# A change to a kernel

A Trainium2 kernel in Tile for eight cores. Each change is traced through the code before it is run; then its result is given, and at the end why.

## The inputs

From the reference program:

~~~python
kernel_name = 'mk_conv_preact_d2_conv_nhwc32_3b29c3'
_drawn_inputs = setup_float32
def setup_float32(seed: int = 0):
    np.random.seed(seed)
    _w = jnp.asarray
    def _rec_inputs():
        import jax
        import jax.numpy as jnp
        _gk = jax.random.key(0)
        x = -7.109e-05 + 0.9999 * jax.random.normal(jax.random.fold_in(_gk, 1), (8, 512, 512, 32), jnp.float32)
        return x
    x = _rec_inputs()
    def _L0_conv_setup():
        import jax, jax.numpy as jnp
        import numpy as np
        B, H, Wd, C = (8, 512, 512, 32)
        MODES = 32
        key = jax.random.key(0)
        k1, k2 = jax.random.split(key)
        x = jax.random.normal(k1, (B, H, Wd, C), dtype=jnp.float32)
        scale = (2.0 / (C + C)) ** 0.5
        W = jax.random.normal(k2, (MODES, MODES, C, C), dtype=jnp.float32) * scale
        return {'x': x, 'W': W}
    _L0_conv_all = _L0_conv_setup()
    _L0_conv_in = {k: v for k, v in _L0_conv_all.items() if k in ('W', )}
    del _L0_conv_all
    def _L1_conv_setup():
        import jax, jax.numpy as jnp
        import numpy as np
        from jax import lax
        K = 5
        PAD = K - 1
        PAD_L = PAD // 2
        PAD_R = PAD - PAD_L
        def _mvcnn_down(inputs, w, b):
            kernel = jnp.transpose(w[:, :, 0, :], (1, 0, 2))
            def conv_row(x):
                return lax.conv_general_dilated(x, kernel, window_strides=(1,), padding=[(PAD_L, PAD_R)], dimension_numbers=('NWC', 'WIO', 'NWC'))
            rows = jnp.transpose(inputs, (1, 0, 2, 3))
            def step(carry, row):
                x = row + carry
                r = jax.nn.relu(conv_row(x) + b)
                return (r, r)
            init = jnp.zeros_like(rows[0])
            _, out_rows = lax.scan(step, init, rows)
            return jnp.transpose(out_rows, (1, 0, 2, 3))
        key = jax.random.key(0)
        k1, k2 = jax.random.split(key)
        B, H, W, C = (16, 256, 256, 32)
        inputs = jax.random.normal(k1, (B, H, W, C), dtype=jnp.float32)
        w = jax.random.normal(k2, (C, K, 1, C), dtype=jnp.float32) * 0.05
        b = jnp.zeros((C,), dtype=jnp.float32)
        return {'inputs': inputs, 'w': w, 'b': b}
    _L1_conv_all = _L1_conv_setup()
    _L1_conv_in = {k: v for k, v in _L1_conv_all.items() if k in ('w', 'b', )}
    del _L1_conv_all
    return {
        "x": x,
        "L0_conv_W": _L0_conv_in["W"],
        "L1_conv_w": _L1_conv_in["w"],
        "L1_conv_b": _L1_conv_in["b"],
    }
def setup_float32(seed=0):
    import zlib
    import numpy as np
    out = dict(_drawn_inputs(seed))
    spreads = {'L1_conv_b': (0.0, 0.1)}
    factors = {}
    for name, (base, spread) in spreads.items():
        noise = np.random.default_rng([zlib.crc32(name.encode()), seed]).standard_normal(out[name].shape)
        drawn = base * np.exp(spread * noise) if base else spread * noise
        out[name] = jnp.asarray(drawn.astype(out[name].dtype))
    for name, factor in factors.items():
        out[name] = (out[name] * factor).astype(out[name].dtype)
    return out
def setup_inputs():
    return {k: jnp.asarray(v).astype(jnp.bfloat16) for k, v in setup_float32(0).items()}
~~~

## The kernel

This version passes the check below.

~~~python
import numpy as np
import ml_dtypes
from concourse import mybir
import concourse.bass as bass
from concourse.libnrt import logical_to_physical_core_id, get_dma_mask_from_physical
BF = mybir.dt.bfloat16
FP = mybir.dt.float32
ALU = mybir.AluOpType
ACTF = mybir.ActivationFunctionType
ET = mybir.EngineType
H = 512
N = 512 * 512
CR = 4
NCH = H // CR
RING = 4
SLOTS = 5
ND = 4
TB = 8
DEPTH = 2
EPS = 1e-5
def input_shard_spec():
    return {
        "x": (("core_a", "core_b", "hbm"), None, None, None),
        "L0_conv_W": (("core_a", "core_b", "hbm"), None, None, None),
    }
def _consts():
    b16 = ml_dtypes.bfloat16
    k = np.arange(32)
    t = np.arange(512)
    ang = 2 * np.pi * ((t[:, None] * k[None, :]) % 512) / 512.0
    cos, sin = np.cos(ang), np.sin(ang)
    F = np.stack([cos, -sin], -1).reshape(4, 128, 64).transpose(1, 0, 2)
    Gre = np.stack([cos, -sin], -1)
    Gim = np.stack([sin, cos], -1)
    G = np.stack([Gre, Gim], 1).reshape(4, 128, 2, 64).transpose(1, 0, 2, 3)
    a = np.where(k == 0, 1.0, 2.0) / N
    Rt = np.concatenate([(cos * a).T, (sin * a).T], 0)
    Rt = Rt.reshape(64, 64, 2, 4).transpose(0, 2, 1, 3)
    E = np.stack([cos, -sin], -1).reshape(512, 64).T
    E2 = np.zeros((128, 2, 512))
    E2[:64, 0] = E
    E2[64:, 1] = E
    I = np.eye(128)
    c = np.arange(128) % 32
    D = (c[:, None] == c[None, :]).astype(float)
    A = (c[:, None] // 2 == c[None, :] // 2).astype(np.float32) / (2.0 * N)
    J = np.zeros((128, 64))
    J[2 * k + 1, 2 * k] = -1.0
    J[2 * k, 2 * k + 1] = 1.0
    cb = lambda v: np.ascontiguousarray(v.reshape(v.shape[0], -1)).astype(b16)
    keep = np.concatenate([cb(E2), cb(I)], 1)
    return keep, np.concatenate([cb(F), cb(G), cb(D), cb(J)], 1), cb(Rt), A
def kernel(tc, ins, outs):
    nc = tc.nc
    x, W, cw, cbias = ins["x"], ins["L0_conv_W"], ins["L1_conv_w"], ins["L1_conv_b"]
    out = outs[0]
    PE, ACT, DVE, SP, g = nc.tensor, nc.scalar, nc.vector, nc.sync, nc.gpsimd
    ost = nc.alloc_sbuf_tensor("ost", [128, RING, 512], BF)
    rcv = nc.alloc_sbuf_tensor("rcv", [128, SLOTS, 7, 512], BF)
    ready = nc.alloc_semaphore("ready")
    sent = [nc.alloc_semaphore(f"sent{i}") for i in range(RING)]
    arrive = [nc.alloc_semaphore(f"arrive{i}") for i in range(SLOTS)]
    credit = [nc.alloc_semaphore(f"credit{i}") for i in range(SLOTS)]
    csent = nc.alloc_semaphore("csent")
    stored = nc.alloc_semaphore("stored")
    dsem = tc.alloc_semaphore("dsem", fresh=True)
    keep_np, big_np, rt_np, f32_np = _consts()
    keep_d = nc.inline_tensor(keep_np, "ckeep")
    big_d = nc.inline_tensor(big_np, "cbig")
    rt_d = nc.inline_tensor(rt_np, "crt")
    f32_d = nc.inline_tensor(f32_np, "cf32")
    import contextlib
    with contextlib.ExitStack() as st:
        cpool = st.enter_context(tc.sbuf_pool(name="const", bufs=1))
        xpool = st.enter_context(tc.sbuf_pool(name="x", bufs=1))
        keep = cpool.tile([128, keep_np.shape[1]], BF, name="keep")
        E2 = keep[:, 0:1024].rearrange("p (a b) -> p a b", a=2)
        I = keep[:, 1024:1152]
        ones_t = cpool.tile([128, 128], BF, name="ones")
        ones = ones_t[:]
        W3 = cpool.tile([128, 3, 128], BF, name="W3")
        kapD = cpool.tile([128, 128], BF, name="kapD")
        bb = cpool.tile([128, 1], BF, name="bb")
        bf = cpool.tile([128, 1], FP, name="bf")
        sm = [cpool.tile([128, 8], FP, name=f"sm{i}") for i in range(4)]
        sct = cpool.tile([128, 24], FP, name="sct")
        sc = [sct[:, i:i + 1] for i in range(24)]
        S2 = cpool.tile([128, 128], BF, name="S2")
        hib = cpool.tile([128, 1], BF, name="hib")
        uL = [cpool.tile([128, 76], BF, name=f"uL{i}") for i in range(2)]
        uR = [cpool.tile([128, 76], BF, name=f"uR{i}") for i in range(2)]
        ptmp = tc.sbuf_pool(name="tmpc", bufs=1)
        xt = {}
        xv = x[0].rearrange("(hc h) w c -> hc h (w c)", h=128)
        for wc in range(4):
            for hc in range(4):
                xt[hc, wc] = xpool.tile([128, 4096], BF, name=f"x{hc}_{wc}")
        tp_ = ptmp.__enter__()
        big = tp_.tile([128, big_np.shape[1]], BF, name="big")
        Rt = tp_.tile([64, 2, 64, 4], BF, name="Rt")
        Agg = tp_.tile([128, 128], FP, name="Agg")
        F = big[:, 0:256].rearrange("p (a b) -> p a b", a=4)
        G = big[:, 256:768].rearrange("p (a r b) -> p a r b", a=4, r=2)
        D = big[:, 768:896]
        J = big[:, 896:960]
        wq = W3[:].rearrange("p a b -> p (a b)")[:, 0:160]
        M3 = tp_.tile([128, 3, 128], BF, name="M3")
        def load(wc, hc):
            SP.dma_start(out=xt[hc, wc][:], in_=xv[hc, :, wc * 4096:(wc + 1) * 4096])
        pW = tc.sbuf_pool(name="pW", bufs=1, side="right")
        Wsb = pW.__enter__().tile([128, 8, 1024], BF, name="Wsb")
        pb = tc.sbuf_pool(name="pb", bufs=1)
        pbp = pb.__enter__()
        XB = pbp.tile([128, 8, 32, 4, 2], BF, name="XB")
        pa = tc.sbuf_pool(name="pa", bufs=1)
        pap = pa.__enter__()
        wmine = pap.tile([128, 1024], BF, name="wmine")
        SP.dma_start(out=big[:], in_=big_d[:, :])
        for wc in range(4):
            for hc in range(4):
                load(wc, hc)
        pman = tc.manual_schedule(engines={ET.Pool})
        pman.__enter__()
        for k in range(4):
            g.dma_start(out=wq[32 * k:32 * k + 32, :], in_=cw.rearrange("i k o c -> i (k o c)"))
            g.dma_start(out=bb[32 * k:32 * k + 32, :], in_=cbias.rearrange("(c o) -> c o", o=1))
        for k in range(4):
            g.dma_start(out=wmine[32 * k:32 * k + 32, :].rearrange("c (x d) -> c x d", d=32), in_=W[k].rearrange("x c d -> c x d"))
        g.dma_start(out=Agg[:], in_=f32_d[:, :])
        g.dma_start(out=Rt[:].rearrange("p a b c -> p (a b c)"), in_=rt_d[:, :])
        g.dma_start(out=keep[:], in_=keep_d[:, :])
        with tc.collective(replica_groups=[list(range(8))], shared_outs=[Wsb[:]], sems=1) as cc:
            (recv,) = cc.sems
            g.keepalive_nop([g.lower_ap(xt[3, 3][:])])
            cc.remote_dma_broadcast_einops(Wsb[:], wmine[:], remote_sem=recv, repeat="R p f -> S p R f")
            cc.wait_inc(recv, 16, acquire=[Wsb[:]])
        def mask_for(s, d):
            m = get_dma_mask_from_physical(s, d)
            bits = [i for i in range(16) if m >> i & 1]
            k = (s * 4) % len(bits)
            return sum(1 << b for b in (bits + bits)[k:k + ND])
        with tc.tile_critical(name="comm", done={(dsem, 1): [ost[:], rcv[:]]}) as section:
            g.sem_inc(dsem, 1)
            for arm in g.switch_core_id(n=128):
                rank = arm.logical % 8
                chip0 = arm.logical - rank
                if rank == 0:
                    for k in range(NCH - SLOTS):
                        g.wait_ge(stored, k + 1)
                        for r in range(1, 8):
                            d = logical_to_physical_core_id(chip0 + r)
                            m = get_dma_mask_from_physical(arm.pa.phys, d)
                            g.remote_sem_update(remote_sem=credit[k % SLOTS], local_sem=csent, pid=d % 8, routing_id=arm.pa.rid, dma_engine_mask=m & -m)
                    g.wait_ge(csent, (NCH - SLOTS) * 7)
                else:
                    d = logical_to_physical_core_id(chip0)
                    m = mask_for(arm.pa.phys, d)
                    for k in range(NCH):
                        g.wait_ge(ready, k + 1)
                        if k >= SLOTS:
                            g.wait_ge(credit[k % SLOTS], k // SLOTS)
                        g.remote_dma(rcv[:, k % SLOTS, rank - 1, :], ost[:, k % RING, :], remote_sem=arrive[k % SLOTS], local_sem=sent[k % RING],
                                     pid=d % 8, routing_id=arm.pa.rid, dma_engine_mask=m)
                    for i in range(RING):
                        g.wait_ge(sent[i], ((NCH - 1 - i) // RING + 1) * ND)
        pman.__exit__(None, None, None)
        za = ACT.partition_id() >> 4
        zs = SP.partition_id() >> 4
        pid = SP.partition_id()
        st.enter_context(tc.manual_schedule(engines={ET.PE, ET.Activation, ET.DVE}))
        def grp(name, i):
            e = str(i.ins.engine)
            other = {"EngineType.Activation": "EngineType.DVE", "EngineType.DVE": "EngineType.Activation"}[e]
            tc.declare_no_dep(i.ins, group=name + other, reason="disjoint parts")
            tc.add_to_no_dep_group(name + e, i.ins)
        DVE.memset(ones, 1.0)
        for i in range(4):
            DVE.memset(sm[i][:], 0.0)
        for t in uL + uR:
            DVE.memset(t[:], 0.0)
        eps = sc[23]
        DVE.memset(eps, EPS)
        DVE.memset(XB[:].rearrange("p a b c d -> p (a b c d)"), 0.0)
        def build_m3():
            DVE.memset(M3[:].rearrange("p a b -> p (a b)"), 0.0)
            DVE.tensor_copy(out=bf[:], in_=bb[:])
            for s in (-1, 0, 1):
                for ri in range(4):
                    for ro in range(4):
                        k = 4 * s + ri - ro + 2
                        if 0 <= k < 5:
                            DVE.tensor_copy(out=M3[32 * ri:32 * ri + 32, s + 1, 32 * ro:32 * ro + 32], in_=wq[32 * ri:32 * ri + 32, 32 * k:32 * k + 32])
        psX = tc.psum_pool(name="psX", bufs=1)
        ppx = psX.__enter__()
        X = ppx.tile([128, 8, 64], FP, name="X")
        SS = ppx.tile([128, 2], FP, name="st")
        psA = tc.psum_pool(name="psA", bufs=1)
        pp = psA.__enter__()
        state = {"ss": True, "x": True}
        def squares(wc, hc):
            res = []
            for qt in range(4):
                s = pap.tile([128, 1024], BF, name="sq", bufs=3)
                src = xt[hc, wc][:, qt * 1024:(qt + 1) * 1024]
                if qt == 1 or (qt == 3 and hc % 2):
                    ACT.activation(s[:], src, ACTF.Square)
                else:
                    DVE.tensor_tensor(out=s[:], in0=src, in1=src, op=ALU.mult)
                res.append(s)
                if qt < 3:
                    continue
            return res
        def ssmm(s):
            for j in range(8):
                PE.matmul(SS[:, 0:1], lhsT=s[:, j * 128:(j + 1) * 128], rhs=ones[:, 0:1], start=state["ss"], stop=True, skip_group_check=True)
                state["ss"] = False
        def stage2(wc, Z):
            PE.matmul(SS[0:32, 1:2], lhsT=Z[:, 0, 0, :], rhs=ones[:, 0:1], start=False, stop=True, skip_group_check=True)
            for gg in range(8):
                for ri in range(2):
                    PE.matmul(X[:, gg, :], lhsT=Z[:, ri, 4 * gg:4 * gg + 4, :].rearrange("p a b -> p (a b)"), rhs=G[:, wc, ri, :],
                              start=state["x"], stop=True, skip_group_check=True)
                    state["x"] = False
        pendz = None
        for wc in range(4):
            zt = [pp.tile([128, 8, 64], FP, name="z", bufs=6) for _ in range(4)]
            for hc in range(4):
                def zmm(c0):
                    for c in range(c0, c0 + 8):
                        PE.matmul(zt[c // 8][:, c % 8, :], lhsT=xt[hc, wc][:, c::32], rhs=F[:, hc, :], start=(hc == 0 and c % 8 == 0), stop=True, skip_group_check=True)
                def sq(qt):
                    s = pap.tile([128, 1024], BF, name="sq", bufs=3)
                    src = xt[hc, wc][:, qt * 1024:(qt + 1) * 1024]
                    if qt == 1 or (qt == 3 and hc % 2):
                        ACT.activation(s[:], src, ACTF.Square)
                    else:
                        DVE.tensor_tensor(out=s[:], in0=src, in1=src, op=ALU.mult)
                    return s
                if wc == 2 and hc == 0:
                    build_m3()
                last = wc == 3 and hc == 3
                sqs = [sq(0), sq(1), sq(2)]
                zmm(0)
                zmm(8)
                ssmm(sqs[0])
                sqs.append(sq(3))
                zmm(16)
                if not last:
                    ssmm(sqs[1])
                zmm(24)
                if last:
                    Z = pap.tile([128, 2, 32, 32], BF, name="Zsb", bufs=1)
                    def evac(b):
                        src = zt[b][:].rearrange("p c (k r) -> p r k c", r=2)
                        dst = Z[:, :, :, 8 * b:8 * b + 8]
                        if b % 2 == 0:
                            grp("Zw", ACT.copy(dst, src))
                        else:
                            grp("Zw", DVE.tensor_copy(out=dst, in_=src))
                    for b in range(4):
                        evac(b)
                    ssmm(sqs[1])
                    ssmm(sqs[2])
                    ssmm(sqs[3])
                    stage2(wc, Z)
                else:
                    if pendz is not None and hc == 0:
                        stage2(*pendz)
                        pendz = None
                    ssmm(sqs[2])
                    ssmm(sqs[3])
                    if hc == 3:
                        Z = pap.tile([128, 2, 32, 32], BF, name="Zsb", bufs=1)
                        for b in range(4):
                            src = zt[b][:].rearrange("p c (k r) -> p r k c", r=2)
                            dst = Z[:, :, :, 8 * b:8 * b + 8]
                            if b % 2 == 0:
                                ACT.copy(dst, src)
                            else:
                                DVE.tensor_copy(out=dst, in_=src)
                        pendz = (wc, Z)
        m1, nm1, var1, s1, is1, Nm = sc[0:6]
        DVE.tensor_copy(out=sm[0][:, 0:1], in_=SS[:, 0:1])
        DVE.tensor_copy(out=sm[0][0:32, 1:2], in_=SS[0:32, 1:2])
        psA.__exit__(None, None, None)
        psB = tc.psum_pool(name="psB", bufs=1)
        pp = psB.__enter__()
        st1 = ppx.tile([128, 2], FP, name="st")
        PE.matmul(st1[:], lhsT=Agg[:], rhs=sm[0][:, 0:2], start=True, stop=True)
        DVE.tensor_copy(out=m1, in_=st1[:, 1:2])
        DVE.tensor_scalar(out=nm1, in0=m1, scalar1=-1.0, scalar2=None, op0=ALU.mult)
        DVE.scalar_tensor_tensor(out=var1, in0=m1, scalar=nm1, in1=st1[:, 0:1], op0=ALU.mult, op1=ALU.add)
        ACT.activation(is1, var1, ACTF.Sqrt, bias=eps)
        DVE.tensor_scalar(out=Nm, in0=m1, scalar1=float(N), scalar2=None, op0=ALU.mult)
        DVE.reciprocal(out=s1, in_=is1)
        for hf in range(2):
            for j in range(4):
                q = slice(32 * j, 32 * j + 32)
                src = X[q, 4 * hf:4 * hf + 4].rearrange("p g (k r) -> p (g k) r", r=2)
                dst = XB[q, 4 * hf:4 * hf + 4, :, j, :].rearrange("p g k r -> p (g k) r")
                if j % 2 == 0:
                    grp("XBw", DVE.tensor_scalar(out=dst, in0=src, scalar1=s1[q], scalar2=None, op0=ALU.mult))
                else:
                    grp("XBw", ACT.activation(dst, src, ACTF.Copy, scale=s1[q]))
            if hf == 0:
                i_ = DVE.tensor_scalar(out=XB[0:32, 0, 0, 0, 0:1], in0=X[0:32, 0, 0:1], scalar1=Nm[0:32], scalar2=s1[0:32], op0=ALU.subtract, op1=ALU.mult)
                tc.add_to_no_dep_group("XBwEngineType.DVE", i_.ins)
        pa.__exit__(None, None, None)
        pd = tc.sbuf_pool(name="pd", bufs=1)
        pdp = pd.__enter__()
        Yd = pdp.tile([128, 8, 32, 2], BF, name="Yd")
        Ysb = pdp.tile([64, 8, 128], BF, name="Ysb")
        XD = pdp.tile([128, 8, 64], BF, name="XD")
        P = pdp.tile([64, 32, 64], BF, name="P")
        junk = pdp.tile([128, 512], BF, name="junk")
        diag = pdp.tile([128, 128], FP, name="diag")
        onesf = pdp.tile([128, 128], FP, name="onesf")
        def extract(src, dst, g0, eng, j, gn):
            q = slice(32 * j, 32 * j + 32)
            ng = src.shape[1]
            s = src[q, :, :, j, :]
            d = dst[q, :, 8 * g0:8 * (g0 + ng)].rearrange("p k (g e) -> p g k e", e=8)
            if eng == "A":
                grp(gn, ACT.copy(d, s))
            else:
                grp(gn, DVE.tensor_copy(out=d, in_=s))
        def ident(hf):
            XI = pp.tile([128, 4, 8, 4, 8], FP, name="A")
            for gg in range(0, 4, 2):
                PE.matmul(XI[:, gg:gg + 2].rearrange("p a b c d -> p (a b c d)"), lhsT=D,
                          rhs=XB[:, 4 * hf + gg:4 * hf + gg + 2].rearrange("p a b c d -> p (a b c d)"), start=True, stop=True, skip_group_check=True)
            return XI
        Ydf = Yd[:].rearrange("p k y r -> p k (y r)")
        XI0 = ident(0)
        MX = pp.tile([128, 8, 8, 4, 8], FP, name="B")
        for gg in range(8):
            for kg in range(8):
                PE.matmul(MX[:, gg, kg], lhsT=Wsb[:, gg, kg * 128:(kg + 1) * 128],
                          rhs=XB[:, gg, 4 * kg:4 * kg + 4].rearrange("p a b c -> p (a b c)"), start=True, stop=True, skip_group_check=True)
            if gg == 3:
                for j in range(4):
                    extract(XI0, XD[:], 0, "A", j, "XDw")
                for j in range(4):
                    extract(MX[:, 0:4], Ydf, 0, "DDDA"[j], j, "Ydw")
        pW.__exit__(None, None, None)
        pdT = tc.sbuf_pool(name="pT", bufs=1, side="right")
        T = pdT.__enter__().tile([128, 64, 128], BF, name="T")
        for j in range(4):
            extract(MX[:, 4:8], Ydf, 4, "DADA"[j], j, "Ydw")
        XI1 = ident(1)
        Yp = pp.tile([64, 8, 128], FP, name="B")
        for kg in range(8):
            PE.matmul(Yp[:, kg], lhsT=Yd[:, kg].rearrange("p y r -> p (y r)"), rhs=I, start=True, stop=True, skip_group_check=True)
        grp("Yw", ACT.copy(Ysb[:, 0:4], Yp[:, 0:4]))
        grp("Yw", DVE.tensor_copy(out=Ysb[:, 4:8], in_=Yp[:, 4:8]))
        PP = pp.tile([64, 32, 64], FP, name="B")
        Yf = Ysb[:].rearrange("p k e -> p (k e)")
        for d in range(32):
            PE.matmul(PP[0:32, d], lhsT=Yf[:, d::32], rhs=I[0:64, 0:64], start=True, stop=True, skip_group_check=True)
            PE.matmul(PP[32:64, d], lhsT=Yf[:, d::32], rhs=J[0:64, :], start=True, stop=True, skip_group_check=True)
        for j in range(4):
            extract(XI1, XD[:], 4, "ADAD"[j], j, "XDw")
        grp("Pw", ACT.copy(P[:, 0:16], PP[:, 0:16]))
        grp("Pw", DVE.tensor_copy(out=P[:, 16:32], in_=PP[:, 16:32]))
        def tstage(d0, nd, tag, engs):
            tp = pp.tile([128, nd, 256], FP, name=tag)
            for i in range(nd):
                for par in range(2):
                    PE.matmul(tp[64 * par:64 * par + 64, i], lhsT=P[:, d0 + i, :], rhs=Rt[:, par].rearrange("p a b -> p (a b)"), start=True, stop=True, skip_group_check=True)
            for i in range(0, nd, 2):
                dst = T[:].rearrange("p q (r d) -> p d (q r)", d=32)[:, d0 + i:d0 + i + 2]
                if engs[i // 2] == "D":
                    grp("Tw", DVE.tensor_copy(out=dst, in_=tp[:, i:i + 2]))
                else:
                    grp("Tw", ACT.copy(dst, tp[:, i:i + 2]))
        y2 = Yd[:].rearrange("p k y r -> p (k y r)")
        xd2 = XD[:].rearrange("p k e -> p (k e)")
        S = sm[1]
        DVE.memset(onesf[:], 1.0)
        DVE.scalar_tensor_tensor(out=S[0:32, 4:5], in0=y2[0:32, 0:1], scalar=0.5 / N, in1=y2[0:32, 0:1], op0=ALU.mult, op1=ALU.mult)
        DVE.scalar_tensor_tensor(out=S[0:32, 5:6], in0=y2[0:32, 1:2], scalar=-0.5 / N, in1=y2[0:32, 1:2], op0=ALU.mult, op1=ALU.mult)
        DVE.tensor_copy(out=S[0:32, 6:7], in_=y2[0:32, 0:1])
        DVE.scalar_tensor_tensor(out=junk[:], in0=y2, scalar=2.0 / N, in1=y2, op0=ALU.mult, op1=ALU.mult, accum_out=S[:, 2:3])
        DVE.scalar_tensor_tensor(out=junk[0:32, 0:64], in0=y2[0:32, 0:64], scalar=-1.5 / N, in1=y2[0:32, 0:64], op0=ALU.mult, op1=ALU.mult, accum_out=S[0:32, 3:4])
        DVE.scalar_tensor_tensor(out=junk[:], in0=xd2, scalar=4.0 / N, in1=y2, op0=ALU.mult, op1=ALU.mult, accum_out=S[:, 0:1])
        DVE.scalar_tensor_tensor(out=junk[0:32, 0:64], in0=xd2[0:32, 0:64], scalar=-2.0 / N, in1=y2[0:32, 0:64], op0=ALU.mult, op1=ALU.mult, accum_out=S[0:32, 1:2])
        tstage(0, 4, "A", "AA")
        tstage(4, 8, "B", "AAAA")
        st2 = ppx.tile([128, 8], FP, name="st")
        PE.matmul(st2[:, 0:7], lhsT=Agg[:], rhs=S[:, 0:7], start=True, stop=True)
        tstage(12, 4, "A", "AD")
        V = sm[2]
        va, vb, vc, m2, dm2, var2, s2, is2, bs, nbs, kap, nkap = sc[6:18]
        ta, tb, hif = sc[18:21]
        DVE.tensor_copy(out=V[:, 0:7], in_=st2[:, 0:7])
        DVE.tensor_tensor(out=va, in0=V[:, 0:1], in1=V[:, 1:2], op=ALU.add)
        DVE.scalar_tensor_tensor(out=vb, in0=va, scalar=is1, in1=var1, op0=ALU.mult, op1=ALU.add)
        DVE.tensor_tensor(out=ta, in0=V[:, 2:3], in1=V[:, 3:4], op=ALU.add)
        DVE.tensor_tensor(out=tb, in0=V[:, 4:5], in1=V[:, 5:6], op=ALU.add)
        DVE.tensor_tensor(out=vc, in0=ta, in1=tb, op=ALU.add)
        DVE.tensor_tensor(out=vb, in0=vb, in1=vc, op=ALU.add)
        DVE.tensor_tensor(out=dm2, in0=V[:, 6:7], in1=V[:, 6:7], op=ALU.mult)
        DVE.tensor_tensor(out=var2, in0=vb, in1=dm2, op=ALU.subtract)
        DVE.tensor_scalar(out=var2, in0=var2, scalar1=0.0, scalar2=None, op0=ALU.max)
        ACT.activation(is2, var2, ACTF.Sqrt, bias=eps)
        DVE.tensor_tensor(out=m2, in0=m1, in1=V[:, 6:7], op=ALU.add)
        DVE.reciprocal(out=s2, in_=is2)
        DVE.tensor_scalar(out=S2[:], in0=I, scalar1=s2, scalar2=None, op0=ALU.mult)
        DVE.tensor_scalar(out=diag[:], in0=I, scalar1=is2, scalar2=None, op0=ALU.mult)
        inv = ppx.tile([128, 128], FP, name="st")
        DVE.tensor_tensor(out=bs, in0=bf[:], in1=is2, op=ALU.mult)
        DVE.tensor_tensor(out=kap, in0=bs, in1=m2, op=ALU.subtract)
        DVE.tensor_scalar(out=nbs, in0=bs, scalar1=-1.0, scalar2=None, op0=ALU.mult)
        tstage(16, 8, "B", "AADA")
        PE.matmul(inv[:], lhsT=onesf[:], rhs=diag[:], start=True, stop=True)
        tstage(24, 4, "A", "AD")
        tstage(28, 4, "B", "AD")
        for s in range(3):
            DVE.scalar_tensor_tensor(out=W3[:, s], in0=M3[:, s], scalar=s2, in1=inv[:], op0=ALU.mult, op1=ALU.mult)
        vv = sm[3]
        DVE.tensor_scalar(out=nkap, in0=kap, scalar1=-1.0, scalar2=None, op0=ALU.mult)
        DVE.tensor_copy(out=hib[:], in_=nkap)
        DVE.tensor_copy(out=hif, in_=hib[:])
        DVE.tensor_copy(out=vv[0:32, 0:1], in_=hif[0:32])
        DVE.tensor_tensor(out=vv[32:64, 0:1], in0=nkap[32:64], in1=hif[32:64], op=ALU.subtract)
        DVE.tensor_scalar(out=kapD[:], in0=D, scalar1=vv[:, 0:1], scalar2=None, op0=ALU.mult)
        pd.__exit__(None, None, None)
        pb.__exit__(None, None, None)
        ptmp.__exit__(None, None, None)
        psB.__exit__(None, None, None)
        psX.__exit__(None, None, None)
        xbp = st.enter_context(tc.sbuf_pool(name="xb", bufs=2))
        rrp = st.enter_context(tc.sbuf_pool(name="rr", bufs=3))
        psC = st.enter_context(tc.psum_pool(name="psC", bufs=1))
        xbs, rrs = {}, {}
        def xbtile(i):
            if i not in xbs:
                if i < 4:
                    t = xbp.tile([128, 4096], BF, name="xb")
                else:
                    t = xpool.tile([128, 4096], BF, name=f"x0_{i % 4}")
                xbs[i] = t[:].rearrange("p (c a h w) -> p c a h w", c=8, a=4, h=4)
            return xbs[i]
        def xrow(h, w0, w1):
            return xbtile(h // 32)[:, (h % 32) // 4, :, h % 4, w0:w1].rearrange("p a w -> p w a")
        def produce(row0, nr, early=False):
            nw = 512 // nr
            hc, ho = row0 // 128, row0 % 128
            fs = []
            n = 0
            for a in range(4):
                for w0 in range(0, 32, nw):
                    cell = {}
                    def mm(kind, i, a=a, w0=w0, cell=cell):
                        def f():
                            if "t" not in cell:
                                cell["t"] = psC.tile([128, nw, nr], FP, name="pr", bufs=2)
                            q = (w0 + i) * 4 + a
                            if kind == 0:
                                PE.matmul(cell["t"][:, i], lhsT=xt[hc, q // 32][:, (q % 32) * 128:(q % 32 + 1) * 128],
                                          rhs=I[:, ho:ho + nr], start=(i == 0), stop=True, skip_group_check=True)
                            else:
                                PE.matmul(cell["t"][:, i], lhsT=T[:, q // 2, :], rhs=E2[:, q % 2, row0:row0 + nr], start=False, stop=True, skip_group_check=True)
                        return f
                    def ev(a=a, w0=w0, cell=cell, n=n):
                        for o in range(0, nr, 32):
                            m = min(nr, 32)
                            c0 = ((row0 + o) % 32) // 4
                            dst = xbtile((row0 + o) // 32)[:, c0:c0 + m // 4, a, :, w0:w0 + nw].rearrange("p c h w -> p w c h")
                            src = cell["t"][:, :, o:o + m].rearrange("p w (c h) -> p w c h", h=4)
                            if early and n % 2:
                                i_ = DVE.tensor_scalar(out=dst, in0=src, scalar1=kap, scalar2=None, op0=ALU.add)
                            else:
                                i_ = ACT.activation(dst, src, ACTF.Identity, bias=kap)
                            if early:
                                grp("xbw", i_)
                    fs += [mm(0, i) for i in range(nw)] + [mm(1, i) for i in range(nw)] + [ev]
                    n += 1
            return fs
        def outwork(k):
            cell = {}
            def kap_mm():
                cell["t"] = psC.tile([128, 4, 128], FP, name="ob", bufs=2)
                rhs = kapD[:].unsqueeze(1).to_broadcast([128, 4, 128])
                PE.matmul(cell["t"][:], lhsT=ones, rhs=rhs, start=True, stop=True, skip_group_check=True)
            fs = [kap_mm]
            xc = xbtile(k // 8)[:, k % 8]
            rc = rrs[k]
            for a in range(4):
                def f(a=a):
                    PE.matmul(cell["t"][:, a], lhsT=rc[:, a].rearrange("p h w -> p (h w)"), rhs=S2[:], start=False, stop=True, skip_group_check=True)
                def f2(a=a):
                    PE.matmul(cell["t"][:, a], lhsT=xc[:, a].rearrange("p h w -> p (h w)"), rhs=I, start=False, stop=True, skip_group_check=True)
                fs += [f2, f]
            def ev():
                if k >= RING:
                    ACT.wait_ge(sent[k % RING], za + (k // RING) * ND)
                i_ = ACT.copy(ost[:, k % RING, :], cell["t"][:].rearrange("p a b -> p (a b)"))
                tc.declare_no_dep(i_.ins, section, reason="slot semaphores order the ring")
                tc.add_to_no_dep_group("ostw", i_.ins)
                n_ = ACT.keepalive_nop([ACT.lower_ap(ost[:, k % RING, :])])
                tc.declare_no_dep(n_.ins, section, reason="slot semaphores order the ring")
                ACT.sem_inc(ready, 1)
            return fs + [ev]
        units = [(0, 32)] + [(r, 32) for r in (32, 64, 96)] + [(r, 64) for r in range(128, 512, 64)]
        span = [None, (0, 30), (38, 62), (70, 94), (98, 126)] + [(r, r + 62) for r in range(128, 448, 64)]
        for f in produce(0, 32, early=True):
            f()
        for t, w0, w1, o in ((uL[0], 0, 18, 1), (uR[0], 14, 32, 2)):
            DVE.tensor_scalar(out=t[:, o:o + 72].rearrange("p (w a) -> p w a", a=4), in0=xrow(0, w0, w1), scalar1=bs, scalar2=None, op0=ALU.subtract)
        work, outq, ui = [], [], 1
        wend = 0
        ps = None
        def fill(part, h):
            m = -(-len(outq) // max(1, 2 * (3 - h % CR) + 2 - part))
            for f in outq[:m]:
                f()
            del outq[:m]
            if work:
                m = -(-len(work) // max(1, 2 * (wend - h) + 2 - part))
                for f in work[:m]:
                    f()
                del work[:m]
        for h in range(H):
            j, k, hh = h % TB, h // CR, h % CR
            n = 4 * (-(-(71 - j) // 4))
            cu, nx = h % 2, (h + 1) % 2
            if hh == 0:
                psL = psC.tile([128, CR, 80], FP, name="psL", bufs=2)
                psR = psC.tile([128, CR, 80], FP, name="psR", bufs=2)
            if ui < len(units) and span[ui][0] == h:
                assert not work
                work, wend = produce(*units[ui]), span[ui][1]
                ui += 1
            def step(dst, src, w0, w1):
                DVE.scalar_tensor_tensor(out=dst.rearrange("p (w a) -> p w a", a=4), in0=src.rearrange("p (w a) -> p w a", a=4), scalar=nbs,
                                         in1=xrow(h + 1, w0, w1), op0=ALU.max, op1=ALU.add)
            for s in range(3):
                PE.matmul(psL[:, hh, 8:8 + n], lhsT=W3[:, s], rhs=uL[cu][:, s:s + n], start=(s == 0), stop=(s == 2), skip_group_check=True)
            if h + 1 < H:
                step(uL[nx][:, 1:1 + n], psL[:, hh, 8:8 + n], 0, n // 4)
                if j == TB - 1:
                    step(uR[nx][:, 2:10], psL[:, hh, 64:72], 14, 16)
            fill(0, h)
            for s in range(3):
                PE.matmul(psR[:, hh, 72 - n:72], lhsT=W3[:, s], rhs=uR[cu][:, 73 - n + s:73 + s], start=(s == 0), stop=(s == 2), skip_group_check=True)
            if h + 1 < H:
                step(uR[nx][:, 74 - n:74], psR[:, hh, 72 - n:72], 32 - n // 4, 32)
                if j == TB - 1:
                    step(uL[nx][:, 65:73], psR[:, hh, 8:16], 16, 18)
            if hh == CR - 1:
                rrs[k] = rrp.tile([128, 4, 4, 32], BF, name="rr")
                for half, src in ((0, psL), (1, psR)):
                    ACT.activation(rrs[k][:].rearrange("p a h w -> p h w a")[:, :, 16 * half:16 * half + 16], src[:, :, 8:72].rearrange("p h (w a) -> p h w a", a=4),
                                   ACTF.Relu, bias=bs)
            fill(1, h)
            if hh == CR - 1:
                assert not outq
                outq = outwork(k)
        for f in outq:
            f()
        for case in tc.Switch({ET.SP: pid != 0}, 2):
            if case == 0:
                with tc.manual_schedule(engines={ET.SP}):
                    dmas = {}
                    def fin(k):
                        n = SP.keepalive_nop([SP.lower_ap(rcv[:, k % SLOTS])])
                        for d in dmas[k]:
                            tc.add_manual_dep(n.ins, d.ins.name, mybir.DependencyInfo(mybir.DependencyClass.Sync, mybir.DependencyReason.DATA), reason="stored")
                        SP.sem_inc(stored, 1)
                        SP.sem_inc(sent[k % RING], ND)
                    for k in range(NCH):
                        SP.wait_ge(ready, zs + (k + 1))
                        d0 = SP.dma_start(out=out[0, k * CR:k * CR + CR].flatten().rearrange("(p f) -> p f", p=128), in_=ost[:, k % RING, :])
                        tc.declare_no_dep(d0.ins, group="ostw", reason="slot semaphores order the ring")
                        SP.wait_ge(arrive[k % SLOTS], zs + (k // SLOTS + 1) * ND * 7)
                        d = SP.dma_start(out=out[1:8, k * CR:k * CR + CR].rearrange("b h w c -> b (h w c)").rearrange("b (p f) -> p b f", p=128), in_=rcv[:, k % SLOTS])
                        dmas[k] = (d0, d)
                        if k >= DEPTH:
                            fin(k - DEPTH)
                    for k in range(NCH - DEPTH, NCH):
                        fin(k)
        pdT.__exit__(None, None, None)
~~~

## The check

Each version is built for the chip and then run in the instruction-level simulator with its race detector on. The run must end, and the outputs must be finite and agree with the reference within bounds. A version can fail by a data race, a semaphore race, a deadlock, NaN or inf, wrong values, a read of memory that it has not written, or a refusal by the build. The simulator fills memory that was never written with NaN and refuses most reads of bytes that still belong to an earlier tile. Tile gives a tile its slot at its first write; tiles of one tag take their slots in the order in which the code first writes them, while other ready work may be reordered; a deadlock over slots is found when the kernel is built.

## Change 1, to the kernel above

~~~diff
--- before.py
+++ after.py
@@ -197,33 +197,28 @@
         psA = tc.psum_pool(name="psA", bufs=1)
         pp = psA.__enter__()
         state = {"ss": True, "x": True}
-        def squares(wc, hc):
-            res = []
-            for qt in range(4):
-                s = pap.tile([128, 1024], BF, name="sq", bufs=3)
-                src = xt[hc, wc][:, qt * 1024:(qt + 1) * 1024]
-                if qt == 1 or (qt == 3 and hc % 2):
-                    ACT.activation(s[:], src, ACTF.Square)
-                else:
-                    DVE.tensor_tensor(out=s[:], in0=src, in1=src, op=ALU.mult)
-                res.append(s)
-                if qt < 3:
-                    continue
-            return res
         def ssmm(s):
             for j in range(8):
                 PE.matmul(SS[:, 0:1], lhsT=s[:, j * 128:(j + 1) * 128], rhs=ones[:, 0:1], start=state["ss"], stop=True, skip_group_check=True)
                 state["ss"] = False
-        def stage2(wc, Z):
+        def stage2(wc, Z, mid=None):
             PE.matmul(SS[0:32, 1:2], lhsT=Z[:, 0, 0, :], rhs=ones[:, 0:1], start=False, stop=True, skip_group_check=True)
             for gg in range(8):
+                if mid is not None and gg == 6:
+                    mid()
                 for ri in range(2):
                     PE.matmul(X[:, gg, :], lhsT=Z[:, ri, 4 * gg:4 * gg + 4, :].rearrange("p a b -> p (a b)"), rhs=G[:, wc, ri, :],
                               start=state["x"], stop=True, skip_group_check=True)
                     state["x"] = False
+        m1, nm1, var1, s1, is1, Nm = sc[0:6]
+        st1 = ppx.tile([128, 2], FP, name="st1")
+        def norm1_stats():
+            DVE.tensor_copy(out=sm[0][:, 0:1], in_=SS[:, 0:1])
+            DVE.tensor_copy(out=sm[0][0:32, 1:2], in_=SS[0:32, 1:2])
+            PE.matmul(st1[:], lhsT=Agg[:], rhs=sm[0][:, 0:2], start=True, stop=True)
         pendz = None
         for wc in range(4):
-            zt = [pp.tile([128, 8, 64], FP, name="z", bufs=6) for _ in range(4)]
+            zt = [pp.tile([128, 8, 64], FP, name="z", bufs=5) for _ in range(4)]
             for hc in range(4):
                 def zmm(c0):
                     for c in range(c0, c0 + 8):
@@ -231,7 +226,7 @@
                 def sq(qt):
                     s = pap.tile([128, 1024], BF, name="sq", bufs=3)
                     src = xt[hc, wc][:, qt * 1024:(qt + 1) * 1024]
-                    if qt == 1 or (qt == 3 and hc % 2):
+                    if qt == 1 or (qt == 3 and hc % 2 and not last):
                         ACT.activation(s[:], src, ACTF.Square)
                     else:
                         DVE.tensor_tensor(out=s[:], in0=src, in1=src, op=ALU.mult)
@@ -253,7 +248,7 @@
                     def evac(b):
                         src = zt[b][:].rearrange("p c (k r) -> p r k c", r=2)
                         dst = Z[:, :, :, 8 * b:8 * b + 8]
-                        if b % 2 == 0:
+                        if b < 3:
                             grp("Zw", ACT.copy(dst, src))
                         else:
                             grp("Zw", DVE.tensor_copy(out=dst, in_=src))
@@ -262,7 +257,7 @@
                     ssmm(sqs[1])
                     ssmm(sqs[2])
                     ssmm(sqs[3])
-                    stage2(wc, Z)
+                    stage2(wc, Z, norm1_stats)
                 else:
                     if pendz is not None and hc == 0:
                         stage2(*pendz)
@@ -279,20 +274,20 @@
                             else:
                                 DVE.tensor_copy(out=dst, in_=src)
                         pendz = (wc, Z)
-        m1, nm1, var1, s1, is1, Nm = sc[0:6]
-        DVE.tensor_copy(out=sm[0][:, 0:1], in_=SS[:, 0:1])
-        DVE.tensor_copy(out=sm[0][0:32, 1:2], in_=SS[0:32, 1:2])
-        psA.__exit__(None, None, None)
-        psB = tc.psum_pool(name="psB", bufs=1)
-        pp = psB.__enter__()
-        st1 = ppx.tile([128, 2], FP, name="st")
-        PE.matmul(st1[:], lhsT=Agg[:], rhs=sm[0][:, 0:2], start=True, stop=True)
         DVE.tensor_copy(out=m1, in_=st1[:, 1:2])
         DVE.tensor_scalar(out=nm1, in0=m1, scalar1=-1.0, scalar2=None, op0=ALU.mult)
         DVE.scalar_tensor_tensor(out=var1, in0=m1, scalar=nm1, in1=st1[:, 0:1], op0=ALU.mult, op1=ALU.add)
         ACT.activation(is1, var1, ACTF.Sqrt, bias=eps)
         DVE.tensor_scalar(out=Nm, in0=m1, scalar1=float(N), scalar2=None, op0=ALU.mult)
         DVE.reciprocal(out=s1, in_=is1)
+        psA.__exit__(None, None, None)
+        psB = tc.psum_pool(name="psB", bufs=1)
+        pp = psB.__enter__()
+        def warm(n):
+            t = pp.tile([128, 4, 8, 4, 8], FP, name="A")
+            for i in range(n):
+                PE.matmul(t[:, 0].rearrange("p a b c -> p (a b c)")[:, 0:128], lhsT=ones, rhs=ones, start=True, stop=True, skip_group_check=True)
+        warm(22)
         for hf in range(2):
             for j in range(4):
                 q = slice(32 * j, 32 * j + 32)
@@ -331,7 +326,6 @@
                           rhs=XB[:, 4 * hf + gg:4 * hf + gg + 2].rearrange("p a b c d -> p (a b c d)"), start=True, stop=True, skip_group_check=True)
             return XI
         Ydf = Yd[:].rearrange("p k y r -> p k (y r)")
-        XI0 = ident(0)
         MX = pp.tile([128, 8, 8, 4, 8], FP, name="B")
         for gg in range(8):
             for kg in range(8):
@@ -339,28 +333,32 @@
                           rhs=XB[:, gg, 4 * kg:4 * kg + 4].rearrange("p a b c -> p (a b c)"), start=True, stop=True, skip_group_check=True)
             if gg == 3:
                 for j in range(4):
-                    extract(XI0, XD[:], 0, "A", j, "XDw")
-                for j in range(4):
-                    extract(MX[:, 0:4], Ydf, 0, "DDDA"[j], j, "Ydw")
+                    extract(MX[:, 0:4], Ydf, 0, "DADA"[j], j, "Ydw")
         pW.__exit__(None, None, None)
         pdT = tc.sbuf_pool(name="pT", bufs=1, side="right")
         T = pdT.__enter__().tile([128, 64, 128], BF, name="T")
         for j in range(4):
             extract(MX[:, 4:8], Ydf, 4, "DADA"[j], j, "Ydw")
-        XI1 = ident(1)
+        XI0 = ident(0)
         Yp = pp.tile([64, 8, 128], FP, name="B")
         for kg in range(8):
             PE.matmul(Yp[:, kg], lhsT=Yd[:, kg].rearrange("p y r -> p (y r)"), rhs=I, start=True, stop=True, skip_group_check=True)
-        grp("Yw", ACT.copy(Ysb[:, 0:4], Yp[:, 0:4]))
+            if kg == 3:
+                grp("Yw", ACT.copy(Ysb[:, 0:4], Yp[:, 0:4]))
         grp("Yw", DVE.tensor_copy(out=Ysb[:, 4:8], in_=Yp[:, 4:8]))
+        for j in range(4):
+            extract(XI0, XD[:], 0, "A", j, "XDw")
+        XI1 = ident(1)
         PP = pp.tile([64, 32, 64], FP, name="B")
         Yf = Ysb[:].rearrange("p k e -> p (k e)")
         for d in range(32):
             PE.matmul(PP[0:32, d], lhsT=Yf[:, d::32], rhs=I[0:64, 0:64], start=True, stop=True, skip_group_check=True)
             PE.matmul(PP[32:64, d], lhsT=Yf[:, d::32], rhs=J[0:64, :], start=True, stop=True, skip_group_check=True)
-        for j in range(4):
-            extract(XI1, XD[:], 4, "ADAD"[j], j, "XDw")
-        grp("Pw", ACT.copy(P[:, 0:16], PP[:, 0:16]))
+            if d == 7:
+                for j in range(4):
+                    extract(XI1, XD[:], 4, "D", j, "XDw")
+            if d == 15:
+                grp("Pw", ACT.copy(P[:, 0:16], PP[:, 0:16]))
         grp("Pw", DVE.tensor_copy(out=P[:, 16:32], in_=PP[:, 16:32]))
         def tstage(d0, nd, tag, engs):
             tp = pp.tile([128, nd, 256], FP, name=tag)
@@ -479,11 +477,11 @@
             return fs
         def outwork(k):
             cell = {}
-            def kap_mm():
-                cell["t"] = psC.tile([128, 4, 128], FP, name="ob", bufs=2)
-                rhs = kapD[:].unsqueeze(1).to_broadcast([128, 4, 128])
-                PE.matmul(cell["t"][:], lhsT=ones, rhs=rhs, start=True, stop=True, skip_group_check=True)
-            fs = [kap_mm]
+            def kap_mm(a):
+                if a == 0:
+                    cell["t"] = psC.tile([128, 4, 128], FP, name="ob", bufs=2)
+                PE.matmul(cell["t"][:, a], lhsT=ones, rhs=kapD[:], start=(a == 0), stop=True, skip_group_check=True)
+            fs, late = [], []
             xc = xbtile(k // 8)[:, k % 8]
             rc = rrs[k]
             for a in range(4):
@@ -491,7 +489,9 @@
                     PE.matmul(cell["t"][:, a], lhsT=rc[:, a].rearrange("p h w -> p (h w)"), rhs=S2[:], start=False, stop=True, skip_group_check=True)
                 def f2(a=a):
                     PE.matmul(cell["t"][:, a], lhsT=xc[:, a].rearrange("p h w -> p (h w)"), rhs=I, start=False, stop=True, skip_group_check=True)
-                fs += [f2, f]
+                fs += [lambda a=a: kap_mm(a), f2]
+                late.append(f)
+            fs += late
             def ev():
                 if k >= RING:
                     ACT.wait_ge(sent[k % RING], za + (k // RING) * ND)
@@ -509,10 +509,10 @@
         for t, w0, w1, o in ((uL[0], 0, 18, 1), (uR[0], 14, 32, 2)):
             DVE.tensor_scalar(out=t[:, o:o + 72].rearrange("p (w a) -> p w a", a=4), in0=xrow(0, w0, w1), scalar1=bs, scalar2=None, op0=ALU.subtract)
         work, outq, ui = [], [], 1
-        wend = 0
+        wend = outend = 0
         ps = None
         def fill(part, h):
-            m = -(-len(outq) // max(1, 2 * (3 - h % CR) + 2 - part))
+            m = -(-len(outq) // max(1, 2 * (outend - h) + 2 - part))
             for f in outq[:m]:
                 f()
             del outq[:m]
@@ -539,15 +539,14 @@
                 PE.matmul(psL[:, hh, 8:8 + n], lhsT=W3[:, s], rhs=uL[cu][:, s:s + n], start=(s == 0), stop=(s == 2), skip_group_check=True)
             if h + 1 < H:
                 step(uL[nx][:, 1:1 + n], psL[:, hh, 8:8 + n], 0, n // 4)
-                if j == TB - 1:
-                    step(uR[nx][:, 2:10], psL[:, hh, 64:72], 14, 16)
             fill(0, h)
             for s in range(3):
                 PE.matmul(psR[:, hh, 72 - n:72], lhsT=W3[:, s], rhs=uR[cu][:, 73 - n + s:73 + s], start=(s == 0), stop=(s == 2), skip_group_check=True)
             if h + 1 < H:
-                step(uR[nx][:, 74 - n:74], psR[:, hh, 72 - n:72], 32 - n // 4, 32)
                 if j == TB - 1:
                     step(uL[nx][:, 65:73], psR[:, hh, 8:16], 16, 18)
+                    step(uR[nx][:, 2:10], psL[:, hh, 64:72], 14, 16)
+                step(uR[nx][:, 74 - n:74], psR[:, hh, 72 - n:72], 32 - n // 4, 32)
             if hh == CR - 1:
                 rrs[k] = rrp.tile([128, 4, 4, 32], BF, name="rr")
                 for half, src in ((0, psL), (1, psR)):
@@ -556,7 +555,7 @@
             fill(1, h)
             if hh == CR - 1:
                 assert not outq
-                outq = outwork(k)
+                outq, outend = outwork(k), (h + 4 if k else h + 2)
         for f in outq:
             f()
         for case in tc.Switch({ET.SP: pid != 0}, 2):
~~~

### Trace

1. The hunks in order.
 - `squares` is removed and `stage2` gains `mid`, called at `gg == 6`. `norm1_stats` is new.
 - `st1` moves up and takes the new PSUM tag `"st1"` in `psX`. Tag `z` goes from `bufs=6` to `bufs=5`.
 - `sq` tests `not last`, and the last `evac` sends three parts to ACT.
 - The statistics chain now precedes `psA.__exit__`. `warm(22)` writes a tile of tag `"A"` in `psB`.
 - `ident(0)` moves behind the MX extraction. The copies of `Yp`, `XI0`, `XI1` and `PP` move or change engine.
 - `kap_mm` is split per column block and `f` goes into `late`. `outend` replaces `3 - h % CR`.
 - The edge `step` calls at `j == TB - 1` move behind the psR matmuls.

2. Name `last` inside `sq`. Is it bound at the first call? `last = wc == 3 and hc == 3` stands before `sqs = [sq(0), sq(1), sq(2)]`, so the closure finds it. `squares` has no caller in the printed code; the loop uses `sq`.

3. `norm1_stats` at `gg == 6`. It reads `SS[:, 0:1]` and `SS[0:32, 1:2]`. In the last pass all four `ssmm` calls are issued before `stage2`, and the `SS[0:32, 1:2]` matmul is the first line of `stage2`, so every term of SS precedes the read in program order and Tile supplies the wait. The matmul into `st1` uses `start=True`. The Trainium skill's PSUM page says such a matmul clears the written bits over its whole bank on the quadrants it writes. If `st1` shared a bank with X, the X sums for `gg` 6 and 7 would be lost. X is 8 x 64 x 4 = 2048 bytes, a full bank, and `st1` has its own tag, so it has its own bank. The accumulation holds.

4. PSUM in the first phase. Tiles in PSUM are padded to one bank, and there are 8 banks of 2 KiB per partition.
 - `psX`: X is 1 bank, tag `"st"` is 1, tag `"st1"` is 1, so 3.
 - `psA`: `z` is 8 x 64 x 4 = 2048 bytes, 1 bank, with `bufs=5`, so 5.
 The total is 8, which just fits. Before the change it was 2 + 6 = 8.

5. Five `z` slots: can they lock? For `wc = 1` the first `zmm(0)` takes the fifth slot, and `zmm(8)` takes a slot that a tile of `wc = 0` has freed. That slot is freed by a copy at `wc = 0, hc = 3`, which waits only on matmuls already issued. The Z tile (`bufs=1`) of `wc = 1` is written after `stage2(*pendz)` at `hc == 0` has read the old one. No cycle arises here.

6. PSUM in the second phase. `psA` is closed and `psB` opened while `psX` stays open: `psX.__exit__` stands far below, after `psB.__exit__`. What does each tag need?
 - Tag `"A"`: `[128, 4, 8, 4, 8]` FP is 1024 values, 4096 bytes, 2 banks. `tstage(0, 4, "A", ...)` is 4 x 256 x 4 = 4096 bytes, the same.
 - Tag `"B"`: `MX` is `[128, 8, 8, 4, 8]`, 2048 values, 8192 bytes, 4 banks. `PP` `[64, 32, 64]` is also 8192 bytes, and `tstage(4, 8, "B", ...)` too.
 So `psB` needs 6 banks. In the old code `psX` held X and `"st"`, 2 banks, because `SS`, `st1`, `st2` and `inv` all carried `name="st"`: 2 + 6 = 8, exactly full. Now `psX` holds X, `"st"` and `"st1"`: 3 + 6 = 9 banks, 18432 bytes against 16384.

7. Could one of the three `psX` banks be given up before `psB` needs it? Tag `"st"` is needed later by `st2` and `inv`, both taken from `ppx`. X is read by the XBw scaling, after `psB` is entered. `st1` is last read by the DVE chain before `psB`, but its slot belongs to the tag `"st1"` of `psX`, which is open until `psX.__exit__`. Nothing in the printed lines returns a single tag's slot to another pool. Could `"st"` and `"st1"` lie in one bank, being small? The one-bank padding answers that, and the drop of `z` from 6 to 5 in the same diff agrees with a whole bank having been spent. The ninth bank does not exist, so the build cannot place tag `"B"` beside the rest.

8. `warm(22)`. It writes `t[:, 0]` columns 0 to 127 from `ones`, which was set by the opening memset. The tile has no reader, and its slot in tag `"A"` passes to `XI0`. No unwritten byte is read.

9. The Yp, PP and XI moves. `Yp[:, 0:4]` is 4 x 128 x 4 = 2048 bytes, one bank, copied after `kg == 3`, while PE goes on to the next bank. `PP[:, 0:16]` is 16 x 64 x 4 = 4096 bytes, two banks, copied after `d == 15`. Both cuts fall on bank edges, away from the group's later `start=True`. `ident(1)` reuses tag `"A"` after the ACT extracts of `XI0`, whose input was issued before `Yp`. The four extracts of XI1 on DVE fill `XD` 32 to 63, and the ACT ones fill 0 to 31; the `XDw` parts are disjoint.

10. `outwork`. `kap_mm(0)` has `start=True` and clears the bits of the 2048-byte `ob` bank. `kap_mm(1..3)` overwrite where bits are clear; each `f2` and later `f` adds. Each column block gets kap, then x, then S2, so the sum is the same.

11. `outend`. For `k = 0`, `h = 3` sets 5: at `h = 5`, part 1, the divisor is 2*0 + 2 - 1 = 1 and the queue empties. For `k = 1`, `h = 7` sets 11, emptied at `h = 11`, part 1, before `assert not outq`. For `k = 127`, `h = 511`, the loop after the rows drains the queue. The assertion holds.

12. Edge steps at `j = 7`: `n = 64`. The uL main step writes columns 1 to 64 and the edge step 65 to 72; the uR edge step writes 2 to 9 and its main step 10 to 73. All targets are the `nx` buffers and disjoint, and the sources psL and psR are written before. The values are unchanged.

13. Weighing. The row loop, accumulation order and statistics trace through soundly. The fault met first is the PSUM budget of step 6: with `psX` at 3 banks and `psB` at 6, nine banks are asked of eight. It arises at build time on every schedule, before any simulation. The forecast is that the build refuses the kernel for lack of PSUM space; the remaining doubt is whether the builder can recover the dead `st1` bank within an open pool.

Verdict before the run: the build refuses it (chance of passing: 10 in 100).

### Result

The version was refused by the build.

~~~text
ValueError: Not enough space for pool "psB" with 12 kb per partition, max_allocated=0 in MemoryType.PSUM. There was 5 banks left
Pool allocated at kernel.py:310
~~~

## Trying a fix

Step 6 found it. The 12 kb that "psB" asks for are its 6 banks, two for tag "A" and four for "B"; the "5 banks left" are 8 less the three of "psX". The extra bank comes from name="st1". The repair returns `st1` to tag "st", created when SS is finished.

~~~diff
--- before.py
+++ after.py
@@ -212,8 +212,10 @@
                     state["x"] = False
         m1, nm1, var1, s1, is1, Nm = sc[0:6]
-        st1 = ppx.tile([128, 2], FP, name="st1")
+        st1 = None
         def norm1_stats():
+            nonlocal st1
             DVE.tensor_copy(out=sm[0][:, 0:1], in_=SS[:, 0:1])
             DVE.tensor_copy(out=sm[0][0:32, 1:2], in_=SS[0:32, 1:2])
+            st1 = ppx.tile([128, 2], FP, name="st")
             PE.matmul(st1[:], lhsT=Agg[:], rhs=sm[0][:, 0:2], start=True, stop=True)
         pendz = None
~~~

"psX" falls to 2 banks, so "psB" with 6 fits exactly; "psA" with 5 leaves one spare. The `st1` matmul takes the slot after both copies of SS, on which it depends anyway, and SS has no later use. The later "st" tiles follow the DVE reads of `st1`. "psC" needs 2 + 2 + 2 + 2 = 8 banks. The remaining risk is a fault in the moved copies or the row loop that the build refusal hid. Chance of passing: 84 in 100.

The patched version passed the check.

The run confirms that the bank total was the only fault that this check found, with `norm1_stats` still called at `gg == 6`; the patched version was not run on a chip. The patch cures the fault, adds no order and gives up only the separate tag. One bank is now spare beside `psA`, so `bufs=5` for `z` is no longer forced. No run tested the change's other hunks alone.

## Why change 1 failed

Tile's allocation rules decide it: a PSUM tag costs whole banks however small its tile, and its slot belongs to the pool until the pool is closed. Before the change, `SS`, `st1`, `st2` and `inv` took turns in the one slot of tag `"st"`, which left exactly the six banks that `psB` needs.

On a chip. The build refuses this version, so no program exists and nothing reaches a chip.

The trace in hindsight. Steps 6 and 7 decided it. Step 1 is inexact in "The edge `step` calls at `j == TB - 1` move behind the psR matmuls": only the uR call does; the uL call already stood behind them. Step 5 names only the pass `wc = 1` and is incomplete. With four tiles a pass and five slots, the `wc = 2` pass has no unused slot left, so its `zmm(0)` too takes a slot that an earlier tile has freed; the step traced no later pass. The patched version keeps `bufs=5` and was built, so its finding of no cycle stands.

The refusal settles the doubt of step 13: the builder does not recover the dead `st1` bank inside an open pool. It also bears out the answer of step 7 that two small tags do not share one bank.

To carry over. When a change gives a PSUM tile its own tag in a pool that stays open, add up whole banks per tag again for every later pool that overlaps it, not only for the phase where the tile is used.
